# A change to a kernel

A Trainium2 kernel in raw Bass. Each change is traced through the code before it is run; then its result is given, and at the end why.

## The inputs

The reference program's inputs, by name, type and shape:

~~~text
x: float32 [32, 128, 1024]
ctx_4096: float32 [32, 128, 1024]
L0_xattn_Wq: float32 [128, 128]
L0_xattn_bq: float32 [128]
L0_xattn_Wk: float32 [128, 128]
L0_xattn_bk: float32 [128]
L0_xattn_Wv: float32 [128, 128]
L0_xattn_bv: float32 [128]
L0_xattn_Wo: float32 [128, 128]
L0_xattn_bo: float32 [128]
L0_xattn_gn_w: float32 [128]
L0_xattn_gn_b: float32 [128]
L1_xattn_Wq: float32 [1024, 1024]
L1_xattn_Aq: float32 [1024, 16]
L1_xattn_Bq: float32 [16, 1024]
L1_xattn_Wk: float32 [1024, 256]
L1_xattn_Ak: float32 [1024, 16]
L1_xattn_Bk: float32 [16, 256]
L1_xattn_Wv: float32 [1024, 256]
L1_xattn_Av: float32 [1024, 16]
L1_xattn_Bv: float32 [16, 256]
L1_xattn_Wo: float32 [1024, 1024]
L1_xattn_Ao: float32 [1024, 16]
L1_xattn_Bo: float32 [16, 1024]
~~~

## The kernel

This version passes the check below. Parts that the changes do not touch are left out, as marked.

~~~python
from contextlib import ExitStack
import concourse.bass as bass
from concourse import mybir
F32 = mybir.dt.float32
F32R = mybir.dt.float32r
BF16 = mybir.dt.bfloat16
ALU = mybir.AluOpType
ACT = mybir.ActivationFunctionType
AX_X = mybir.AxisListType.X
P = 128
BANK = 512
DMA = 16
def xattn_two_layers(nc, x, ctx_4096, Wq0, bq0, Wk0, bk0, Wv0, bv0, Wo0, bo0, gn_w, gn_b,
                     Wq, Aq, Bq, Wk, Ak, Bk, Wv, Av, Bv, Wo, Ao, Bo, out):
    B, E, L = x.shape
# ... lines 16 to 18 left out
    NC = HID // P
    HALF = HID // 2
    H0, D0 = 8, E // 8
    NH, HD = 32, HID // 32
    NKV = KV // HD
    GROUP = NH // NKV
    GQ = P // HD
    NQ = NKV // GQ
    HEADS = GQ * GROUP
    RING = 3
    HALVES = B * NQ
    GB = 4
    NG = B // GB
    PAIRS = B // 2
    PRODUCTS = 7
# ... lines 34 to 39 left out
    with ExitStack() as ctx:
# ... lines 41 to 55 left out
        q_dram = scratch("q_dram", (HALVES, P, 2, GROUP * P))
        lse_dram = scratch("lse_dram", (NG, P, 2, P))
        v_dram = scratch("v_dram", (B, P, KV))
        wo_dram = scratch("wo_dram", (4, P, GROUP, BANK))
# ... lines 60 to 93 left out
        columns = sb("columns", [P, 5])
        bq_col, bv_col, bo_col, gnw_col, gnb_col = (columns[:, i:i + 1] for i in range(5))
# ... lines 96 to 122 left out
        SCORE_ROWS, STACK_ROWS, LSE_ROWS = slice(0, 3 * HD), slice(0, 3 * HD + 2), slice(3 * HD, 3 * HD + 2)
        BOTH_ROWS, THIRD_ROWS = slice(0, 2 * HD), slice(2 * HD, 3 * HD)
        PIECE = 2 * GROUP * BANK * 4
# ... lines 126 to 130 left out
        q_stack = [sb(f"q_stack{i}", [3 * HD + 2, GQ, GROUP, P], F32R) for i in range(RING)]
# ... lines 132 to 135 left out
        op = {0: sb("op0", [P, 2, GROUP, P], F32R)}
        last_place = at[0]
        op[1] = sb("op1", [P, 2, GROUP, P], F32R)
        maxes = sb("maxes", [P, GB * GB * NQ, GQ, GROUP])
        sums = sb("sums", [P, GB * GB * NQ, GQ, GROUP])
# ... lines 141 to 150 left out
        def tile_at(name, place, dtype=F32):
            at[0] = place
            return sb(name, [P, GROUP, BANK], dtype)
        w_blk = [tile_at(f"w_blk{i}", block_place[i]) for i in range(4)]
        w_sum = {m: tile_at(f"w_sum{m}", place) for m, place in sum_place.items()}
# ... lines 156 to 158 left out
        wo = [[tile_at(f"wo{m}_{part}", place[m], F32R) for part, place in enumerate((hi_place, lo_place))]
              for m in range(PRODUCTS)]
        at[0] = hT_place + PIECE
        for m in range(2, 6):
            op[m] = sb(f"op{m}", [P, 2, GROUP, P], F32R)
# ... lines 164 to 166 left out
        h_blk = [sb(f"h_blk{i}", [P, BANK]) for i in range(2)]
        lse_rows = sb("lse_rows", [P, 1, 2, P])
        at[0] = q_place + 4 * 2 * GB * 2 * P
        op[6] = sb("op6", [P, 2, GROUP, P], F32R)
        h_blk += [sb(f"h_blk{i}", [P, BANK]) for i in (2, 3)]
# ... lines 172 to 177 left out
        S = {n: ctx.enter_context(nc.semaphore(n)) for n in (
# ... lines 179 to 186 left out
            "st1_mm", "dev", "nm", "st2", "st2_mm", "ve", "pow", "gsc", "gbi", "h", "kv_mm",
            "kv", "kv_keys", "kT_mm", "kT_hi", "kT", "h_out0", "h_out1", "kv_out0", "kv_out1", "stack_ones",
            "h_in0", "h_in1", "hT_mm", "hT_hi", "hT_lo", "q_mm", "q_hi", "q_lo", "q_out0", "q_out1",
            *(f"score_in{i}" for i in range(4)),
            "score_keys0", "score_keys1", *(f"again_in{i}" for i in range(4)), "rows_in0", "rows_in1", "v_in0", "v_in1", "sc_mm", "max", "neg", "exp",
            "ln", "lse", "lse_mm", "lse_hi", "lse_lo", "lse_out0", "lse_out1", "lse_out2", "lse_out3",
            "st_mm", "st_exp", "pv_mm", "c", "comb", "op_hi", "op_lo", "o_mm", "kept", "o",
            "wo_in0", "wo_in1", "wo_in2", "wo_in3", "wo_hi", "wo_lo", "wo_mix",
            "h_blk0", "h_blk1", "h_blk2", "h_blk3", "out0", "out1", "out2", "out3")}
        CONST = {n: i + 1 for i, n in enumerate((
            "zero_kv", "ident_zero", "mask_zero", "ident", "above", "mask", "ones", "avg", "zero_q", "zero_o"))}
        units = [("kv", c, 0) for c in range(NC)]
        units += [("q", c, half) for c in range(NC) for half in range(2)]
        units += [("o", *of) for c in range(GROUP) for of in ((c, 0), (c, 1), (c + GROUP, 1), (c + GROUP, 0))]
        N_UNITS = len(units)
        FIRST_Q, FIRST_O = NC, NC + 2 * NC
        def units_of(b):
            if b < 2:
                return ()
            if b < 5:
                return (FIRST_Q + b - 2,)
            if b < 7:
# ... lines 209 to 214 stand in the diff
            if n < FIRST_O:
                return DMA * ((n - FIRST_Q) // 2 + 1)
            return DMA * NC + DMA * GQ * ((n - FIRST_O) // 2 + 1)
        def raw_piece(n):
            return wkv_raw[:, units[n][1], :] if n < FIRST_Q else w_raw[raw_of(n)][:]
        def prep_parts(n):
            m, c, half = units[n]
            raw = raw_piece(n)
            if m == "kv":
                return raw, wkv_hi[:, c, :], wkv_lo[:, c, :]
            hi, lo = (wq[:, half * GROUP:(half + 1) * GROUP, part, c, :].rearrange(
                "p j (g d) -> p g j d", g=GQ) for part in range(2))
            return raw.rearrange("p (g j d) -> p g j d", g=GQ, j=GROUP), hi, lo
        def raw_out(n):
            return DMA * ((n - FIRST_O) // 2 + 1)
        factors = {"kv": ((Ak, 0, Bk, 0), (Av, R, Bv, KV)), "q": ((Aq, 0, Bq, 0),), "o": ((Ao, 0, Bo, 0),)}
        LORA_IN = {"kv": 8 * DMA, "q": 4 * DMA, "o": 11 * DMA}
        LORA_AT = {"kv": 0, "q": 2, "o": 4}
        small_uses = [(("lora", m, h), "lora_aT", LORA_AT[m] + h + 1) for m in ("kv",) for h in range(2)]
        small_uses += [(("prep", n), "prep_merged", n + 1) for n in range(NC)]
        for b in range(1, B):
# ... lines 236 to 238 left out
            small_uses += [(("prep", n), "prep_merged", n + 1) for n in units_of(b)[-1:]]
# ... lines 240 to 244 left out
        for b in range(B):
            for n in units_of(b)[:-1]:
# ... lines 247 to 253 left out
        END = QUERY_SLOTS + STEP * PAIRS
# ... lines 255 to 261 left out
        SCORE_UNITS = HALVES * GROUP
        score_slot, score_at, log_slot, log_steps = {}, {}, {}, set()
        rest = 0
        for w in range(FIRST_SCORES, END):
# ... lines 266 to 268 left out
            if chunk < len(LOG_GROUPS) and n >= GB * NQ * GROUP * (LOG_GROUPS[chunk][-1] + 1):
# ... lines 270 to 272 left out
                elif i == 0:
                    log_slot[chunk] = w + 7
                    log_steps.add(pair)
# ... lines 276 to 279 left out
            elif w < QUERY_SLOTS:
# ... lines 281 to 305 left out
        turn_freed = {}
        last_in = {}
        for i in range(2 * B):
            turn_freed[i] = last_in.get(turn_bank(i), -1) + 1
            last_in[turn_bank(i)] = i
        def score_half(n):
            group, of = divmod(n // GQ, GB * NQ)
            q, b = divmod(of, GB)
            return NQ * (GB * group + b) + q
        def score_bank(n):
            return bank(5 + n % 3 if score_slot[n] < LAST_EARLY else 6 + n % 2)
        EARLY_SCORES = sum(w < LAST_EARLY for w in score_slot.values())
        score_freed = {}
        last_in = {}
        for n in range(SCORE_UNITS):
            where = 5 + n % 3 if n < EARLY_SCORES else 6 + n % 2
            score_freed[n] = last_in.get(where, -1) + 1
            last_in[where] = n
        def again_bank(n):
            return bank(4 + n % 2)
        def out_bank(pair, m):
            if pair == PAIRS - 1 and m > 2:
# ... lines 328 to 333 stand in the diff
        last_in = {}
        for n in range(SCORE_UNITS):
            score_place[n] = n % 8 if score_slot[n - n % 2] < FIRST_STACK_LAST else n % GROUP
            place_freed[n] = last_in.get(score_place[n], -1) + 1
            last_in[score_place[n]] = n
        TWO_STACKS = sum(score_slot[n - n % 2] < FIRST_STACK_LAST for n in score_slot)
        def place_in(n):
            return 2 * DMA * (sum(score_place[e] == score_place[n] for e in range(0, n, 2)) + 1)
        def again_stack(k):
            return q_stack[2 - k % 2]
        def queries_out(k):
            b, q = divmod(k, NQ)
            return (NC * (b // GB) + GROUP * q + GROUP) // 2 - 1
        WO_LOADS = {QUERY_SLOTS + w: i for i, w in enumerate((-31, -28, -23, -18))}
        WO_UPPER = {}
        for m, halves in enumerate(((-24, -23), (-11, -10), (-7, -6), (-3, -2), (0, 1), (4, 5), (8, 9))):
            for half, w in enumerate(halves):
                WO_UPPER.setdefault(QUERY_SLOTS + w, []).append((m, half))
        WO_LOWER = {}
        for m, halves in enumerate(((-18, -17), (-8, -7), (-4, -3), (-2, -1), (6, 7), (8, 9), (10, 11))):
            for half, w in enumerate(halves):
                WO_LOWER.setdefault(QUERY_SLOTS + w, []).append((m, half))
# ... lines 356 to 365 left out
        for n in range(0, HALVES * GQ, 2):
            if n >= 2 * GQ:
                w = again_slot(n + 1 - 2 * GQ) + 1
            elif n >= GQ:
# ... lines 370 to 380 left out
        def log_columns(chunk):
            first = LOG_GROUPS[chunk][0] % GB * GB * NQ
            return slice(first, first + GB * NQ * len(LOG_GROUPS[chunk]))
        def hT_tile(i):
            b, half = divmod(i, 2)
            return [hT[(b // GB + 1) % 2][:, b % GB // 2, part, GROUP * half:GROUP * (half + 1), b % 2 * P:(b % 2 + 1) * P]
                    for part in range(2)]
        def turned(i):
            return bank(turn_bank(i)).rearrange("p (c n) -> p c n", c=GROUP)
# ... lines 390 to 393 left out
        def tensor_program(pe):
# ... lines 395 to 411 left out
            def stack_lora(m, half):
                pe.wait_ge(S[f"lora_stack_{m}"], 3)
                if m != "kv" and half == 1:
                    pe.wait_ge(S["lora_aT"], LORA_AT[m] + 1)
                ps = small_bank("lora", m, half)
                for c in range(4):
                    t = pe.transpose(ps[:, c * P:(c + 1) * P], lora_a3[m][:, 4 * half + c, :], ident[:])
                t.then_inc(S["lora_turn"], 1)
# ... lines 420 to 440 left out
            def gram_products(b):
# ... lines 442 to 444 left out
                if units_of(b - 1)[:-1]:
                    pe.wait_ge(S["prep_merged"], units_of(b - 1)[0] + 1)
                if b - 1 in STACKED:
                    pe.wait_ge(S["lora_aT"], LORA_AT[STACKED[b - 1]] + 2)
# ... lines 449 to 454 left out
            def kv_products(b, chunks):
                for c in chunks:
# ... lines 457 to 521 left out
            def turn_h(i):
# ... lines 523 to 525 left out
                elif i < 2:
                    pe.wait_ge(S["yT_lo"], 2 * B)
                elif turn_bank(i) == 3:
# ... lines 529 to 533 left out
                for c in range(GROUP):
                    m = pe.transpose(bank(turn_bank(i))[:, c * P:(c + 1) * P],
                                     h_in[b % 2][:, (GROUP * half + c) * P:(GROUP * half + c + 1) * P], ident[:])
                m.then_inc(S["hT_mm"], 1)
            def project_first(w):
# ... lines 539 to 545 left out
                for c in range(quarter % 2 * GROUP, quarter % 2 * GROUP + GROUP):
                    for part, of in ((0, 0), (1, 0), (0, 1)):
                        m = pe.matmul(bank(u)[:, 2 * both * P:2 * (both + 1) * P], wq[:, u, part, c, :], hT[1][:, both, of, c, :],
                                      start=c == 0 and part == 0 and of == 0, stop=c == NC - 1 and of == 1)
                if both and quarter % 2:
                    m.then_inc(S["q_mm"], 1)
            def project_q(w):
# ... lines 553 to 557 left out
                for c in (2 * quarter, 2 * quarter + 1):
                    for part, of in ((0, 0), (1, 0), (0, 1)):
                        m = pe.matmul(bank(u % 2).rearrange("p (a n) -> p a n", a=2), wq[:, block, part, c, :],
                                      hT[(group + 1) % 2][:, :, of, c, :],
                                      start=c == 0 and part == 0 and of == 0, stop=c == NC - 1 and of == 1)
                if quarter == 3:
                    m.then_inc(S["q_mm"], 1)
            def project_o(pair, m, part):
                done = READS * pair
                if part == 0:
                    pe.wait_ge(S["op_lo"], PRODUCTS * pair + m + 1)
                    if pair == 0:
                        pe.wait_ge(S["wo_lo"], 2 * (m + 1))
                    if m == 0:
                        if pair:
                            pe.wait_ge(S["o"], done - 4)
                        else:
                            pe.wait_ge(S["hT_lo"], 2 * B)
                    elif m == 1:
                        if pair:
                            pe.wait_ge(S["o"], done - 1)
                        else:
                            pe.wait_ge(S["q_lo"], NC * NG - 1)
                    elif m == 2:
                        if pair:
                            pe.wait_ge(S["o"], done)
                        else:
                            pe.wait_ge(S["q_lo"], NC * NG)
                    elif pair == PAIRS - 1:
                        if m < 5:
                            pe.wait_ge(S["st_exp"], HALVES * GQ)
                        else:
                            pe.wait_ge(S["exp"], GQ * SCORE_UNITS)
                    elif m == 3:
                        pe.wait_ge(S["o"], done + 2)
                    elif m < 6:
# ... lines 594 to 603 stand in the diff
                k, g = divmod(n, GQ)
                place = score_place[n]
                if n == 0:
                    pe.wait_ge(S["h"], B)
                    pe.wait_ge(S["kT"], B)
                    pe.wait_ge(S["ve"], B)
                if g == 0:
                    pe.wait_ge(S[f"score_keys{k % 2}"], 2 * DMA * (k // 2 + 1))
                if n % 2 == 0:
                    pe.wait_ge(S[f"score_in{place // 2}"], place_in(n))
                if score_freed[n]:
                    pe.wait_ge(S["exp"], GQ * score_freed[n])
                for j in range(GROUP):
                    m = pe.matmul(score_bank(n)[:, j * P:(j + 1) * P], q_stack[place // GQ][SCORE_ROWS, g, j, :],
                                  k_stack[SCORE_ROWS, k % 2, g, :], start=True, stop=True)
                m.then_inc(S["sc_mm"], 1)
            def turn_log(chunk):
                before = sum(len(groups) for groups in LOG_GROUPS[:chunk])
                columns = log_columns(chunk)
                pe.wait_ge(S["lse"], chunk + 1)
                if chunk >= 2:
                    pe.wait_ge(S["c"], sum(w <= log_slot[chunk] + LOG_TURN for w in context_at))
                elif chunk:
# ... lines 627 to 629 left out
                for i in range(len(LOG_GROUPS[chunk])):
                    first = columns.start + i * GB * NQ
# ... lines 632 to 666 left out
            for half in range(2):
                stack_lora("kv", half)
# ... lines 669 to 690 left out
            for b in range(1, B):
# ... lines 692 to 698 left out
                if b in STACKED:
                    stack_lora(STACKED[b], 0)
# ... lines 701 to 704 left out
                for n in units_of(b)[:-1]:
# ... lines 706 to 710 left out
                if b in STACKED:
                    stack_lora(STACKED[b], 1)
# ... lines 713 to 721 left out
                for n in units_of(b)[-1:]:
# ... lines 723 to 727 left out
            for w in range(END):
# ... lines 729 to 734 left out
                elif w < QUERY_SLOTS:
# ... lines 736 to 753 left out
        def scalar_program(act):
            def stack_lora(m, half):
                act.wait_ge(S["lora_turn"], LORA_AT[m] + half + 1)
                act.copy(lora_aT[m][:, half * BANK:(half + 1) * BANK], small["lora", m, half]).then_inc(S["lora_hi"], 1)
# ... lines 758 to 768 left out
            def prep_round(n):
                raw, hi, lo = prep_parts(n)
                if n == FIRST_Q:
                    act.wait_ge(S["lora_b_lo"], 2)
                    act.wait_ge(S["lora_aT"], LORA_AT["q"] + 2)
                    act.wait_ge(S["wkv_lo_pool"], NC // 2)
                    act.wait_ge(S["wkv_lo_dve"], NC // 2)
                act.wait_ge(S["prep_merged"], n + 1)
                act.copy(hi, raw).then_inc(S["prep_hi"], 1)
            def out_hi(m, half):
                of = slice(2 * half, 2 * half + 2)
# ... lines 780 to 785 left out
                act.copy(wo[m][0][:, of, :], wo_raw[m][:, of, :]).then_inc(S["wo_hi"], 1)
# ... lines 787 to 823 left out
            def evacuate_n1(b):
                if b:
                    act.wait_ge(S["mix_mm"], b)
                act.wait_ge(S["n1_mm"], b + 1)
                act.copy(n1[:], small["n1", b][:, 0:P]).then_inc(S["n1"], 1)
# ... lines 829 to 851 left out
            def exponents(n):
# ... lines 853 to 858 left out
                for j in range(GROUP):
# ... lines 860 to 862 left out
            def logarithms(chunk):
                part = sums[:, log_columns(chunk), :, :].rearrange("p h g j -> p (h g j)")
                act.wait_ge(S["exp"], GQ * GROUP * GB * NQ * (LOG_GROUPS[chunk][-1] + 1))
# ... lines 866 to 875 left out
            def evacuate_context(k):
                if k == 0:
                    act.wait_ge(S["hT_mm"], 2 * B)
                if k >= 4:
                    act.wait_ge(S["comb"], 4 * (k // 4 - 1) + (1, 4, 3, 2)[k % 4])
                    act.wait_ge(S["op_lo"], PRODUCTS * (k // 4 - 1) + (5, 6, 4, 7)[k % 4])
                    if k % 4 == 2:
                        act.wait_ge(S["o"], READS * (k // 4 - 1) + 3)
                act.wait_ge(S["pv_mm"], k + 1)
                act.copy(c_sb[:, k % 4, :], bank(3)).then_inc(S["c"], 1)
            def keep_product(pair):
                act.wait_ge(S["op_lo"], PRODUCTS * pair + 4)
                act.wait_ge(S["o_mm"], PRODUCTS * pair + 1)
                act.copy(c_sb[:, 2, :], out_bank(pair, 0)).then_inc(S["kept"], 1)
# ... lines 890 to 893 left out
            for half in range(2):
                stack_lora("kv", half)
# ... lines 896 to 899 left out
            prep_round(0)
            begin_gram(0)
            turn_layer0()
            prep_round(1)
            prep_round(2)
            split_x(0)
            softmax0(0)
            prep_round(3)
            evacuate_n1(0)
            prep_round(4)
            round_mix(0)
            round_yT(1, 0)
            prep_round(5)
            round_yT(1, 1)
            prep_round(6)
            prep_round(7)
            sum_y(1)
            evacuate_kv(0)
            for b in range(1, B):
                last = b == B - 1
                if b == 1:
                    begin_gram(b)
                    split_x(b)
                else:
                    split_x(b)
                    begin_gram(b)
                scale_bias(b)
                if b in STACKED:
                    stack_lora(STACKED[b], 0)
                if b - 1 in STACKED:
                    round_factor(STACKED[b - 1])
                if units_of(b - 1) and units_of(b - 1)[-1] < FIRST_O:
                    prep_round(units_of(b - 1)[-1])
                round_yT(b + 1, 0)
                softmax0(b)
                if last:
# ... lines 936 to 944 stand in the diff
                if last:
                    round_hT(2)
# ... lines 947 to 954 stand in the diff
            for w in range(END + 1):
                for n in again_at.get(w - 1, ()):
                    probabilities(n)
                if w - 1 in context_at:
                    evacuate_context(context_at[w - 1])
                pair, i = step_of(w)
                if 0 <= pair < PAIRS and i == 2:
                    keep_product(pair)
                if w - 1 in turn_at and turn_at[w - 1] < 8:
                    round_hT(turn_at[w - 1])
                if w == 4:
                    write_h(B - 1)
                for part in WO_UPPER.get(w, ()):
                    out_hi(*part)
                if w in log_at:
                    logarithms(log_at[w])
                if w in score_at:
                    exponents(score_at[w])
        def vector_program(dve):
            def stack_lora(m, half):
                ps = small["lora", m, half]
                dst = lora_aT[m][:, half * BANK:(half + 1) * BANK]
                dve.wait_ge(S["lora_hi"], LORA_AT[m] + half + 1)
                dve.tensor_tensor(dst[32:64, :], ps[32:64, :], f32(dst[32:64, :]), ALU.subtract).then_inc(S["lora_aT"], 1)
            def rest_factor(m, half):
                of = slice(half * BANK, (half + 1) * BANK)
                dve.wait_ge(S["lora_b_hi"], 2 + (m == "o"))
                dve.tensor_tensor(lora_b[m][64:96, of], lora_b3[m][64:96, of], f32(lora_b[m][64:96, of]),
                                  ALU.subtract).then_inc(S["lora_b_lo"], 1)
# ... lines 984 to 989 left out
            def prep_merge(n):
# ... lines 991 to 997 left out
                dve.scalar_tensor_tensor(raw, small["prep", n], LORA_SCALE, raw, ALU.mult, ALU.add).then_inc(S["prep_merged"], 1)
            def begin_gram(b):
# ... lines 1000 to 1002 left out
                dve.tensor_tensor(gram[:], bank(3)[:, 0:P], gram_mixed[:], ALU.add).then_inc(S["gram_h"], 1)
            def finish_gram(b):
                dve.wait_ge(S["gram_h"], b + 1)
                dve.wait_ge(S["gram_turn"], b + 1)
                dve.tensor_tensor(gram[:], small["gram", b][:, 0:P], gram[:], ALU.add).then_inc(S["gram"], 1)
            def evacuate_t1(b):
                dve.wait_ge(S["ysum"], b + 1)
                dve.wait_ge(S["t1_mm"], b + 1)
                dve.scalar_tensor_tensor(t1[:], bqk[:, 1, :], y_sum[:, b % 2:b % 2 + 1], small["t1", b][:, 0:P],
                                         ALU.mult, ALU.add).then_inc(S["t1"], 1)
            def partition_stats(b):
# ... lines 1014 to 1020 left out
                dve.tensor_scalar(st, mv[:, 0:1], xbias, None, ALU.add).then_inc(S["st"], 1)
            def deviation(b):
# ... lines 1023 to 1027 left out
                dve.tensor_scalar(st2, dev, dev, mv[:, 1:2], ALU.mult, ALU.add).then_inc(S["st2"], 1)
            def norm_factors(b):
# ... lines 1030 to 1032 left out
                dve.tensor_scalar(ve, small["st2", b][:, 0:1], EPS, None, ALU.add).then_inc(S["ve"], 1)
            def norm_scale(b):
# ... lines 1035 to 1038 left out
                dve.tensor_scalar(gbi, nm, gsc, gnb_col, ALU.mult, ALU.add).then_inc(S["gbi"], 1)
            def softmax0_begin(b):
# ... lines 1041 to 1045 left out
                dve.scalar_tensor_tensor(att[:], small["s", b][:, 0:P], SCORE0, score_bias[:],
                                         ALU.mult, ALU.add).then_inc(S["s_sb"], 1)
# ... lines 1048 to 1056 left out
            def add_mix(b):
                ps = small["mix", b]
                dve.wait_ge(S["mix_mm"], b + 1)
                dve.tensor_tensor(mix[:], ps[:, 0:P], ident[:], ALU.add).then_inc(S["mix"], 1)
                dve.tensor_tensor(xbias, ps[:, P:P + 1], bo_col, ALU.add).then_inc(S["xbias"], 1)
# ... lines 1062 to 1080 left out
            def split_q(u):
                pair, of = divmod(u, 2)
                hi, lo = (q_part[pair % 2][:, part, :, of, :] for part in range(2))
# ... lines 1084 to 1089 left out
                if pair >= 2 and of == 0:
# ... lines 1091 to 1095 left out
            def maxima(n):
# ... lines 1097 to 1103 left out
                dve.tensor_reduce(largest, score_bank(n).rearrange("p (j t) -> p j t", j=GROUP), AX_X,
# ... lines 1105 to 1109 left out
            def log_sums(chunk):
                part, top = (t[:, log_columns(chunk), :, :].rearrange("p h g j -> p (h g j)") for t in (sums, maxes))
                dve.wait_ge(S["max"], GROUP * GB * NQ * (LOG_GROUPS[chunk][-1] + 1))
                dve.wait_ge(S["ln"], chunk + 1)
                dve.scalar_tensor_tensor(top, part, 1.0 / SCORE1, top, ALU.mult, ALU.add).then_inc(S["lse"], 1)
            def log_split(chunk):
# ... lines 1116 to 1121 left out
                elif chunk:
# ... lines 1123 to 1127 left out
            def out_lo(m, half):
                of = slice(2 * half, 2 * half + 2)
# ... lines 1130 to 1132 left out
                dve.tensor_tensor(wo[m][1][:, of, :], wo_raw[m][:, of, :], f32(wo[m][0][:, of, :]),
                                  ALU.subtract).then_inc(S["wo_lo"], 1)
            def split_op(pair, m):
# ... lines 1136 to 1141 left out
                if pair:
                    dve.wait_ge(S["o_mm"], PRODUCTS * (pair - 1) + m + 1)
                elif m == 1:
                    dve.wait_ge(S["lse_out1"], DMA)
                elif m == 6:
                    dve.wait_ge(S["q_out1"], 2 * DMA * NC * NG // 4)
                elif m:
                    dve.wait_ge(S["q_mm"], NC * NG)
                dve.tensor_scalar(op_part(m, 0), tile, 1.0, None, ALU.mult).then_inc(S["op_hi"], 1)
                dve.wait_ge(S["op_hi"], PRODUCTS * pair + m + 1)
                dve.tensor_tensor(op_part(m, 1), tile, f32(op_part(m, 0)), ALU.subtract).then_inc(S["op_lo"], 1)
            def combine(pair, which):
                a11, a12, a21, a22 = (c_sb[:, i, :] for i in range(4))
                if which == 1:
                    dve.wait_ge(S["c"], 4 * pair + 4)
                    dve.wait_ge(S["op_lo"], PRODUCTS * pair + 1)
                    dve.tensor_tensor(a11, a11, a21, ALU.subtract).then_inc(S["comb"], 1)
                elif which == 2:
                    if pair == 0:
                        dve.wait_ge(S["q_out0"], 2 * DMA * NC * NG // 4)
                    else:
                        dve.wait_ge(S["o"], READS * (pair - 1) + 9)
                    dve.wait_ge(S["comb"], 4 * pair + 1)
                    dve.tensor_tensor(s2_sb[:], a22, a11, ALU.subtract).then_inc(S["comb"], 1)
                elif which == 3:
                    dve.wait_ge(S["comb"], 4 * pair + 2)
                    dve.tensor_tensor(a21, a21, a22, ALU.add).then_inc(S["comb"], 1)
                else:
                    dve.wait_ge(S["op_lo"], PRODUCTS * pair + 2)
                    dve.wait_ge(S["comb"], 4 * pair + 3)
                    dve.tensor_tensor(a12, a12, s2_sb[:], ALU.subtract).then_inc(S["comb"], 1)
            def add_out(pair, which):
                def to(block, *terms):
                    dve.tensor_tensor(block[:], *terms, ALU.add).then_inc(S["o"], 1)
                done, products = READS * pair, PRODUCTS * pair
                m1, m2, m3, m4, m5, m6 = (out_bank(pair, m) for m in range(1, PRODUCTS))
                dve.wait_ge(S["o_mm"], products + {1: 1, 2: 2, 3: 3, 4: 3, 5: 4, 6: 4, 7: 5, 8: 5, 9: 5, 10: 6, 11: 7}[which])
                if which == 1:
                    dve.wait_ge(S["h_blk0"], DMA * (pair + 1))
                    dve.wait_ge(S["kept"], pair + 1)
                    to(h_blk[0], c_sb[:, 2, :], h_blk[0][:])
                elif which == 2:
                    dve.wait_ge(S["o"], done + 1)
                    to(h_blk[0], m1, h_blk[0][:])
                elif which == 3:
                    dve.wait_ge(S["op_lo"], products + 3)
                    dve.wait_ge(S["comb"], 4 * (pair + 1))
                    to(s2_sb, m2, c_sb[:, 2, :])
                elif which == 4:
                    dve.wait_ge(S["h_blk1"], DMA * (pair + 1))
                    dve.wait_ge(S["o"], done + 3)
                    to(h_blk[1], s2_sb[:], h_blk[1][:])
                elif which == 5:
                    dve.wait_ge(S["h_blk2"], DMA * (pair + 1))
                    to(h_blk[2], m3, h_blk[2][:])
                elif which == 6:
                    dve.wait_ge(S["o"], done + 4)
                    to(h_blk[1], m3, h_blk[1][:])
                elif which == 7:
                    dve.wait_ge(S["o"], done + 4)
                    to(s2_sb, m4, s2_sb[:])
                elif which == 8:
                    dve.wait_ge(S["o"], done + 7)
                    to(h_blk[2], s2_sb[:], h_blk[2][:])
                elif which == 9:
                    dve.wait_ge(S["h_blk3"], DMA * (pair + 1))
                    dve.wait_ge(S["o"], done + 7)
                    to(h_blk[3], s2_sb[:], h_blk[3][:])
# ... lines 1210 to 1218 stand in the diff
                dve.tensor_scalar(lora_a3["kv"][:, :, 32 * q:32 * q + 2 * R], lora_a["kv"][:, :, 0:2 * R], 1.0, None,
                                  ALU.mult).then_inc(S["lora_stack_kv"], 1)
            dve.wait_ge(S["lora_b_hi"], 1)
            dve.tensor_tensor(lora_b["kv"][64:96, :], lora_b3["kv"][64:96, :], f32(lora_b["kv"][64:96, :]),
                              ALU.subtract).then_inc(S["lora_stack_kv"], 1)
            def prep_lower(n):
                raw, hi, lo = prep_parts(n)
                dve.wait_ge(S["prep_hi"], n + 1)
                dve.tensor_tensor(lo, raw, f32(hi), ALU.subtract).then_inc(S["wkv_lo_dve"], 1)
            rest_yT(0, 0)
            for half in range(2):
                stack_lora("kv", half)
            rest_yT(0, 1)
            prep_merge(0)
            dve.wait_ge(S["const"], CONST["mask"])
            dve.wait_ge(S["bias_in"], 3 * DMA)
            dve.tensor_scalar(bq_scaled[:], bq_col, SCORE0 * L, None, ALU.mult).then_inc(S["bq_scaled"], 1)
            dve.wait_ge(S["bqk"], 1)
            dve.wait_ge(S["bq_scaled"], 1)
            dve.scalar_tensor_tensor(score_bias[:], bqk[:, 1, :], bq_scaled[:], score_bias[:],
                                     ALU.mult, ALU.add).then_inc(S["score_bias"], 1)
            prep_merge(1)
# ... lines 1241 to 1253 left out
            rest_mix(0)
            prep_lower(3)
            rest_yT(1, 0)
            prep_merge(7)
            prep_lower(5)
            rest_yT(1, 1)
            prep_lower(7)
            for b in range(1, B):
                partition_stats(b - 1)
                begin_gram(b)
                finish_gram(b)
                deviation(b - 1)
                evacuate_t1(b)
                norm_factors(b - 1)
                if b in STACKED:
                    stack_lora(STACKED[b], 0)
                softmax0_begin(b)
                norm_scale(b - 1)
                rest_yT(b + 1, 0)
                softmax0_end(b)
                for n in units_of(b)[:-1]:
# ... lines 1275 to 1285 stand in the diff
                if last:
# ... lines 1287 to 1292 stand in the diff
                for n in units_of(b)[-1:]:
                    prep_merge(n)
                if last:
                    split_hT(3)
            rest_kT(B - 1)
            partition_stats(B - 1)
            for w in range(END + 1):
                if w in score_at:
                    maxima(score_at[w])
                if w - 1 in turn_at:
                    split_hT(turn_at[w - 1])
                if w == 2:
                    deviation(B - 1)
                if w == 3:
                    norm_factors(B - 1)
                if w == 4:
                    norm_scale(B - 1)
                if w == 6:
                    split_q(0)
                if w % 4 == 0 and 8 <= w <= QUERY_SLOTS:
                    split_q(w // 4 - 1)
                chunk = log_chunk(w, LOG_ADD)
# ... lines 1315 to 1324 left out
                if 0 <= pair < PAIRS:
# ... lines 1326 to 1343 left out
                if -1 <= pair < PAIRS - 1:
# ... lines 1345 to 1348 left out
        def gpsimd_program(pool):
# ... lines 1350 to 1373 left out
            def out_sum(made, a, b):
                for c in range(GROUP):
                    done = pool.tensor_tensor(made[:, c, :], a[:, c, :], b[:, c, :], ALU.subtract)
                done.then_inc(S["wo_mix"], 1)
# ... lines 1378 to 1390 left out
                pool.wait_ge(S["q_mm"], used + 4)
                pool.wait_ge(S["wo_mix"], 3)
                out_sum(w_sum[6], b21, w_sum[2])
            def power(b):
                pool.wait_ge(S["ve"], b + 1)
                pool.tensor_tensor(rstd, ve, minus_half[:], ALU.pow).then_inc(S["pow"], 1)
            def stack_lora(m):
                stack = S[f"lora_stack_{m}"]
                pool.wait_ge(S["const"], CONST[f"zero_{m}"])
                pool.wait_ge(S[f"lora_in_{m}"], LORA_IN[m])
                for q in range(3):
                    pool.tensor_scalar(lora_a3[m][:, :, 32 * q:32 * q + R], lora_a[m][:, :, 0:R], 1.0, None,
                                       ALU.mult).then_inc(stack, 1)
            def lower_x(b):
                pool.wait_ge(S["x_hi"], b + 1)
                pool.tensor_tensor(x_lo[:], x_in[b % 2][:], f32(x_hi[:]), ALU.subtract).then_inc(S["x_lo"], 1)
            prep_rest(0)
            prep_rest(2)
            pool.wait_ge(S["att"], 1)
            lower_x(0)
            prep_rest(4)
            prep_rest(6)
# ... lines 1413 to 1421 stand in the diff
                    prep_rest(n)
            power(B - 1)
            pool.wait_ge(S["prep_mm"], N_UNITS)
            pool.wait_ge(S["h"], B)
            pool.memset(k_stack[LSE_ROWS, :, :, :].bitcast(F32), -1.0).then_inc(S["stack_ones"], 1)
            pool.wait_ge(S["stack_ones"], 1)
            out_weights()
        def sync_program(sp):
            def load_lora_a(m):
                for a, first, b, col in factors[m]:
                    if m == "o":
                        rows = a.rearrange("(q g j d) r -> q g d j r", q=NQ, g=GQ, j=GROUP)
                        for q in range(NQ):
                            for g in range(GQ):
                                sp.dma_start(lora_a[m][g * HD:(g + 1) * HD, q * GROUP:(q + 1) * GROUP, first:first + R],
                                             rows[q, g]).then_inc(S["lora_in_o"], DMA)
                    else:
                        sp.dma_start(lora_a[m][:, :, first:first + R],
                                     a.rearrange("(c p) r -> p c r", p=P)).then_inc(S[f"lora_in_{m}"], DMA)
            def load_lora_b(m):
                sp.wait_ge(S["const"], CONST[f"zero_{m}"])
                for a, first, b, col in factors[m]:
# ... lines 1444 to 1460 left out
            def load_raw(n):
# ... lines 1462 to 1464 left out
                of = slice(half * BANK, (half + 1) * BANK)
# ... lines 1466 to 1468 left out
                elif n >= FIRST_O + 2:
                    sp.wait_ge(S[f"wo_out{i}"], raw_out(n - 2))
                if m == "q":
                    sp.dma_start(w_raw[i][:], Wq[c * P:(c + 1) * P, of]).then_inc(S[f"w_raw{i}"], DMA)
                else:
                    rows = Wo.rearrange("(q g j d) n -> q j g d n", q=NQ, g=GQ, j=GROUP)[c // GROUP, c % GROUP]
                    for g in range(GQ):
                        sp.dma_start(w_raw[i][g * HD:(g + 1) * HD, :], rows[g, :, of]).then_inc(S[f"w_raw{i}"], DMA)
            def finish_unit(n):
                m, c, half = units[n]
                if m == "o":
                    sp.wait_ge(S["prep_merged"], n + 1)
                    sp.dma_start(wo_dram[(n - FIRST_O) % 4, :, c % GROUP, :], w_raw[raw_of(n)][:]).then_inc(
                        S[f"wo_out{raw_of(n)}"], DMA)
                    load_raw(n + 1)
                elif n + 2 <= FIRST_O:
# ... lines 1485 to 1499 left out
            def put_q(pair):
                group, of = divmod(pair, NC // 2)
                q, j = divmod(2 * of, GROUP)
# ... lines 1503 to 1512 left out
            def load_keys(place, k, done):
                sp.dma_start(f32(k_stack[BOTH_ROWS, place, :, :]).rearrange("r g t -> r (g t)"),
                             k_dram[k, 0].unsqueeze(1).to_broadcast([HD, 2, GQ * P])).then_inc(done, DMA)
                sp.dma_start(f32(k_stack[THIRD_ROWS, place, :, :]).rearrange("r g t -> r (g t)"),
                             k_dram[k, 1]).then_inc(done, DMA)
# ... lines 1518 to 1525 left out
            def load_stack(stack, k, g, done):
                places = f32(stack[:, g:g + 2, :, :]).rearrange("r g j n -> r g (j n)")
                rows = q_dram[k, g * HD:(g + 2) * HD].rearrange("(g d) a n -> g d a n", g=2)
                sp.dma_start(places[BOTH_ROWS], rows.rearrange("g d a n -> (d a) g n")).then_inc(done, DMA)
                sp.dma_start(places[THIRD_ROWS], rows[:, :, 0, :].rearrange("g d n -> d g n")).then_inc(done, DMA)
# ... lines 1531 to 1541 left out
            def load_again(n):
# ... lines 1543 to 1545 left out
                elif n >= GQ:
# ... lines 1547 to 1550 left out
            def load_rows(k):
                group, of = divmod(k, GB * NQ)
# ... lines 1553 to 1557 left out
                sp.dma_start(f32(again_stack(k)[LSE_ROWS, :, :, :]).rearrange("a g j n -> a (g j) n"),
                             lse_dram[group, of * HEADS:(of + 1) * HEADS].rearrange("r a n -> a r n")).then_inc(
# ... lines 1560 to 1566 left out
            def put_log(chunk):
                groups = LOG_GROUPS[chunk]
                tile = lse_rows if chunk >= 2 else lse_first
                sp.wait_ge(S["lse_lo"], chunk + 1)
                sp.dma_start(lse_dram[groups[0]:groups[-1] + 1].rearrange("e p a n -> p e a n"),
                             tile[:, 0:len(groups), :, :]).then_inc(S[f"lse_out{chunk}"], DMA)
            def load_wo(i):
                for tile in range(2):
                    sp.wait_ge(S[f"wo_out{tile}"], raw_out(N_UNITS - 2 + tile))
                sp.wait_ge(S["q_mm"], NC * (NG - 1))
                sp.dma_start(w_blk[i][:], wo_dram[i]).then_inc(S[f"wo_in{i}"], DMA)
            def block_of(pair, i):
                return 2 * pair + i // 2, slice((0, 1, 1, 0)[i] * BANK, ((0, 1, 1, 0)[i] + 1) * BANK)
            def load_block(pair, i):
                if pair >= PAIRS:
                    return
                b, of = block_of(pair, i)
                if pair:
                    sp.wait_ge(S[f"out{i}"], DMA * pair)
                else:
                    sp.wait_ge(S[f"q_out{i // 2}"], 2 * DMA * NC * NG // 4)
                sp.dma_start(h_blk[i][:], h_dram[b][:, of]).then_inc(S[f"h_blk{i}"], DMA)
# ... lines 1589 to 1595 stand in the diff
            def load_wkv(i):
                chunks = slice(i * NC // 2, (i + 1) * NC // 2)
                sp.dma_start(wkv_raw[:, chunks, 0:KV],
                             Wk.rearrange("(c p) n -> p c n", p=P)[:, chunks, :]).then_inc(S[f"wkv_in{i}"], DMA)
                sp.dma_start(wkv_raw[:, chunks, KV:2 * KV],
                             Wv.rearrange("(c p) n -> p c n", p=P)[:, chunks, :]).then_inc(S[f"wkv_in{i}"], DMA)
            for row, src in ((0, bq0), (1, bk0)):
                sp.dma_start(bias_rows[:, row, :], src.rearrange("(a n) -> a n", a=1)).then_inc(S["bias_in"], DMA)
            sp.dma_start(bq_col, bq0.rearrange("(n a) -> n a", a=1)).then_inc(S["bias_in"], DMA)
            load_wkv(0)
            for i, src in enumerate((Wq0, Wk0, Wo0)):
                sp.dma_start(w0_raw[:, i, :], src).then_inc(S["w0_in"], DMA)
            load_wkv(1)
            load_x(0)
            sp.dma_start(wv0[:], Wv0).then_inc(S["cols_in"], DMA)
            for col, src in ((bv_col, bv0), (bo_col, bo0), (gnw_col, gn_w), (gnb_col, gn_b)):
                sp.dma_start(col, src.rearrange("(n a) -> n a", a=1)).then_inc(S["cols_in"], DMA)
            load_y(1)
            load_lora_a("q")
            load_lora_b("q")
            load_raw(FIRST_Q)
            load_raw(FIRST_Q + 1)
            load_lora_a("o")
            load_lora_b("o")
            for b in range(B):
# ... lines 1621 to 1626 left out
                if b and units_of(b - 1):
                    finish_unit(units_of(b - 1)[-1])
# ... lines 1629 to 1635 left out
                for n in units_of(b)[:-1]:
                    finish_unit(n)
            write_kv(B - 1)
            for w in range(END + 2):
# ... lines 1640 to 1666 left out
                    load_wo(WO_LOADS[w])
                if w == QUERY_SLOTS - 2:
                    load_block(0, 0)
                    load_block(0, 1)
                if w == QUERY_SLOTS + 3:
                    load_block(0, 2)
                    load_block(0, 3)
                if 0 <= pair < PAIRS:
                    if i == 5:
                        write_block(pair, 0)
                    if i == 10:
                        load_block(pair + 1, 0)
                    if i == 12:
                        write_block(pair, 2)
                    if i == 14:
                        write_block(pair, 1)
                    if i == 15:
                        load_block(pair + 1, 2)
                if 0 < pair <= PAIRS:
                    if i == 1:
                        write_block(pair - 1, 3)
                        load_block(pair, 1)
# ... lines 1689 to 1695 stand in the diff
                tensor_program(eng)
            @block.scalar
            def _(eng):
                scalar_program(eng)
            @block.vector
            def _(eng):
                vector_program(eng)
            @block.gpsimd
            def _(eng):
                gpsimd_program(eng)
            @block.sync
            def _(eng):
                sync_program(eng)
_INS = ["x", "ctx_4096",
        "L0_xattn_Wq", "L0_xattn_bq", "L0_xattn_Wk", "L0_xattn_bk", "L0_xattn_Wv", "L0_xattn_bv",
        "L0_xattn_Wo", "L0_xattn_bo", "L0_xattn_gn_w", "L0_xattn_gn_b",
        "L1_xattn_Wq", "L1_xattn_Aq", "L1_xattn_Bq", "L1_xattn_Wk", "L1_xattn_Ak", "L1_xattn_Bk",
        "L1_xattn_Wv", "L1_xattn_Av", "L1_xattn_Bv", "L1_xattn_Wo", "L1_xattn_Ao", "L1_xattn_Bo"]
def kernel(**inputs):
    import numpy as np
    import concourse.bacc as bacc
    from concourse.bass_utils import run_bass_kernel_spmd
# ... lines 1718 to 1728 left out
~~~

## The check

Each version is built for the chip and then run in the instruction-level simulator with its race detector on. The run must end, and the outputs must be finite and agree with the reference within bounds. A version can fail by a data race, a semaphore race, a deadlock, NaN or inf, wrong values, a read of memory that it has not written, or a refusal by the build. The simulator fills memory that was never written with NaN and refuses most reads of bytes that still belong to an earlier tile.

## Change 1, to the kernel above

~~~diff
--- before.py
+++ after.py
@@ -209,6 +209,7 @@
                 return (FIRST_Q + 2 * b - 7, FIRST_Q + 2 * b - 6)
             return (FIRST_Q + b,)
         STACKED = {1: "q", 3: "o"}
+        FACTOR_END = 8
         def raw_of(n):
             return (n - FIRST_Q) % 2
         def raw_in(n):
@@ -328,6 +329,7 @@
                 return bank(m + 1)
             return bank(2 if m in (0, 4) else (m in (2, 5)) ^ (pair % 2))
         READS = 11
+        LAST_PRODUCT = (PAIRS - 1, PRODUCTS - 1)
         BLOCK_DONE = (2, 10, 8, 11)
         FIRST_STACK_LAST = LAST_EARLY - 4
         score_place, place_freed = {}, {}
@@ -594,10 +596,16 @@
                         pe.wait_ge(S["o"], done + 3)
                     else:
                         pe.wait_ge(S["o"], done + 6)
-                for c in (2 * part, 2 * part + 1):
+                if (pair, m) == LAST_PRODUCT:
+                    chunks, columns = range(GROUP), slice(part * 2 * P, (part + 1) * 2 * P)
+                else:
+                    chunks, columns = (2 * part, 2 * part + 1), slice(0, 4 * P)
+                for c in chunks:
                     for of, w in ((0, 0), (0, 1), (1, 0)):
-                        mm = pe.matmul(out_bank(pair, m), op[m][:, of, c, :], wo[m][w][:, c, :],
+                        mm = pe.matmul(out_bank(pair, m)[:, columns], op[m][:, of, c, :], wo[m][w][:, c, columns],
                                        start=c == 0 and of == 0 and w == 0, stop=c == GROUP - 1 and of == 1)
+                if part == 0 and (pair, m) == LAST_PRODUCT:
+                    mm.then_inc(S["o_mm"], 1)
                 if part == 1:
                     mm.then_inc(S["o_mm"], 1)
             def scores(n):
@@ -936,9 +944,11 @@
                     round_hT(0)
                 write_h(b - 1)
                 round_yT(b + 1, 1)
+                evacuate_n1(b)
                 if b in STACKED:
                     stack_lora(STACKED[b], 1)
-                evacuate_n1(b)
+                for n in units_of(b)[:-1]:
+                    prep_round(n)
                 if last:
                     round_hT(1)
                 round_mix(b)
@@ -947,8 +957,6 @@
                 evacuate_kv(b)
                 evacuate_kT(b - 1)
                 sum_y(b + 1)
-                for n in units_of(b)[:-1]:
-                    prep_round(n)
                 if last:
                     round_hT(3)
             evacuate_kT(B - 1)
@@ -1210,9 +1218,15 @@
                 elif which == 10:
                     dve.wait_ge(S["o"], done + 6)
                     to(h_blk[1], m5, h_blk[1][:])
+                elif pair < PAIRS - 1:
+                    dve.wait_ge(S["o"], done + 9)
+                    to(h_blk[3], m6, h_blk[3][:])
                 else:
                     dve.wait_ge(S["o"], done + 9)
-                    to(h_blk[3], m6, h_blk[3][:])
+                    for half in range(2):
+                        columns = slice(half * 2 * P, (half + 1) * 2 * P)
+                        dve.wait_ge(S["o_mm"], products + 7 + half)
+                        dve.tensor_tensor(h_blk[3][:, columns], m6[:, columns], h_blk[3][:, columns], ALU.add).then_inc(S["o"], 1)
             dve.wait_ge(S["const"], CONST["zero_kv"])
             dve.wait_ge(S["lora_in_kv"], LORA_IN["kv"])
             for q in range(3):
@@ -1275,11 +1289,11 @@
                     prep_merge(n)
                 if b - 1 in STACKED:
                     rest_factor(STACKED[b - 1], 0)
+                if b == FACTOR_END:
+                    rest_factor("o", 1)
                 rest_yT(b + 1, 1)
-                if b in STACKED:
-                    stack_lora(STACKED[b], 1)
-                if b - 1 in STACKED:
-                    rest_factor(STACKED[b - 1], 1)
+                if b - 1 in STACKED and STACKED[b - 1] == "q":
+                    rest_factor("q", 1)
                 last = b == B - 1
                 if last:
                     split_hT(0)
@@ -1287,6 +1301,8 @@
                     split_hT(1)
                 add_mix(b)
                 rest_mix(b)
+                if b in STACKED:
+                    stack_lora(STACKED[b], 1)
                 if last:
                     split_hT(2)
                 rest_kT(b - 1)
@@ -1413,9 +1429,12 @@
             stack_lora("q")
             for b in range(1, B):
                 lower_x(b)
+                if units_of(b - 1)[:-1]:
+                    power(b - 1)
                 if units_of(b - 1) and units_of(b - 1)[-1] < FIRST_O:
                     prep_rest(units_of(b - 1)[-1])
-                power(b - 1)
+                if not units_of(b - 1)[:-1]:
+                    power(b - 1)
                 if b == 1:
                     stack_lora("o")
                 for n in units_of(b)[:-1]:
@@ -1589,7 +1608,12 @@
             def write_block(pair, i):
                 b, of = block_of(pair, i)
                 sp.wait_ge(S["o"], READS * pair + BLOCK_DONE[i])
-                sp.dma_start(out[b][:, of], h_blk[i][:]).then_inc(S[f"out{i}"], DMA)
+                if pair < PAIRS - 1 or i < 3:
+                    sp.dma_start(out[b][:, of], h_blk[i][:]).then_inc(S[f"out{i}"], DMA)
+                else:
+                    sp.dma_start(out[b][:, of][:, 0:2 * P], h_blk[i][:, 0:2 * P]).then_inc(S[f"out{i}"], DMA)
+                    sp.wait_ge(S["o"], READS * PAIRS + 1)
+                    sp.dma_start(out[b][:, of][:, 2 * P:4 * P], h_blk[i][:, 2 * P:4 * P]).then_inc(S[f"out{i}"], DMA)
             load_lora_a("kv")
             load_y(0)
             load_lora_b("kv")
@@ -1689,7 +1713,7 @@
                     if i == 6:
                         load_block(pair, 3)
             for i in range(4):
-                sp.wait_ge(S[f"out{i}"], DMA * PAIRS)
+                sp.wait_ge(S[f"out{i}"], DMA * (PAIRS + (i == 3)))
         with nc.Block() as block:
             @block.tensor
             def _(eng):
~~~

### Trace

1. Hunks in order.
 - `FACTOR_END = 8` and `LAST_PRODUCT = (PAIRS - 1, PRODUCTS - 1)`: constants.
 - `project_o`: the last product of the last pair is split by columns instead of by chunks, with a second `o_mm` increment. It touches `out_bank(pair, 6)`, `op[6]`, `wo[6]`.
 - ACT: `evacuate_n1(b)` goes before `stack_lora(.., 1)`, and `prep_round` of `units_of(b)[:-1]` goes before `round_mix`.
 - DVE `add_out` 11: for the last pair, two half-width adds into `h_blk[3]`, with waits on `o_mm`, each incrementing `o`.
 - DVE: `rest_factor("o", 1)` moves to b = 8; `stack_lora(.., 1)` moves behind `rest_mix(b)`.
 - Pool: `power(b - 1)` goes before `prep_rest` in some rounds.
 - SP: the last `write_block(.., 3)` becomes two DMAs, and the final wait on `out3` becomes `DMA * (PAIRS + 1)`.

2. Unit numbers. `units_of` gives () for b < 2, one unit for b = 2..4, two for b = 5 and 6, then `(FIRST_Q + b,)`. With the indexing implied by 4-chunk groups and NC = 8, FIRST_Q = 8 and FIRST_O = 24. So b = 2 handles 8, b = 5 handles (11, 12), b = 6 handles (13, 14), b = 15 handles 23, and b = 16 handles the first "o" unit, 24.

3. Is `lora_b_lo` still counted right? `rest_factor("q", 0)` and `("q", 1)` run at b = 2, giving 2. ACT's `prep_round(8)` runs at b = 3 and waits `S["lora_b_lo"], 2`, which is met by those two. `("o", 0)` at b = 4 gives 3, and `("o", 1)` at b = 8 gives 4. The first "o" unit comes at b = 16, so the factor is ready. Its own wait is `lora_b_hi` 3, raised by ACT's `round_factor("o")` at b = 4. The PE's wait on the count stands in left-out lines. No fault is shown.

4. Can the moved `stack_lora(.., 1)` close a cycle at b = 1 or 3? DVE waits `lora_hi` for LORA_AT + 2. ACT raises that after `evacuate_n1(b)`, which waits `n1_mm` b + 1 and `mix_mm` b. On the PE, half 1 waits `lora_aT` for LORA_AT + 1, which half 0 raised earlier. The shown PE wait for the final count is in `gram_products(b)`: `if b - 1 in STACKED: pe.wait_ge(S["lora_aT"], ... + 2)`. This suggests that the LoRA turn borrows the gram bank rather than the n1 or mix bank. DVE now raises the count after `add_mix(b)`, so a cycle would need the PE to run `gram_products(b + 1)` ahead of the mix of b. The lines that place it are left out, so nothing printed shows a cycle.

5. ACT `prep_round(11)` at b = 5 needs `prep_merged` 12. DVE's `prep_merge(11)` stands before `rest_yT(b + 1, 1)` and `add_mix(b)`, so it does not depend on ACT's later `round_mix`. Unit 10 was rounded earlier in the same round through `units_of(4)[-1]`, so `prep_hi` keeps the order 10, 11, 12. Unit 12 follows at b = 6. This closes.

6. Pool at b = 6 now runs `power(5)` before `prep_rest(12)`. `power(5)` waits `ve` 6, raised in DVE's `norm_factors(5)`. That stands before `prep_merge(13)`, which is the next DVE use of raw data. Raw 13 is reloaded after unit 11, not 12. The moved `power` therefore does not wait on work behind it in the shown lines. At b = 5, `units_of(4)[:-1]` is empty, so the old order holds.

7. Arithmetic of the column split. Part 0 takes chunks 0..3 and columns 0:256, with `start` only at c = 0, of = 0, w = 0 and twelve matmuls. Part 1 does the same for 256:512. Does part 1's `start` damage part 0's sums? The Trainium skill's PSUM page says the flag clears written bits over the bank and not data, and part 0's group is already complete. Only one group is open at a time. The values survive. The operands `wo[6][w][:, c, columns]` and `op[6][:, of, c, :]` were ready under the part 0 waits (`op_lo`, and `wo_lo` during pair 0). Widths agree at 256.

8. Counts. Before the last product, `o_mm` is products + 6. Part 0 makes it products + 7 and part 1 products + 8. DVE's table gives 7 for which = 11, then the loop waits products + 7 and products + 8. `split_op` waits at most PRODUCTS * (PAIRS - 2) + 7, so the extra increment reaches nobody else. DVE raises `o` to READS * PAIRS and then READS * PAIRS + 1. SP waits `READS * pair + 11` = READS * PAIRS for columns 0:256, then READS * PAIRS + 1 for the rest. Both DMAs raise `out3`, and only the full total DMA * (PAIRS + 1) is waited for, so no partial count is trusted. The two adds write disjoint columns of `h_blk[3]`, and the prior writer is add 9, ordered by `S["o"], done + 9`.

9. What does the PE do while DVE makes the first add? For m > 2 in the last pair, `out_bank` returns `bank(m + 1)`, so m = 6 gives bank 7 for both parts. DVE is released by part 0's `mm.then_inc(S["o_mm"], 1)` and reads `m6[:, 0:256]`, which is bank 7 on all 128 partitions. The PE's next part is `project_o(.., 6, 1)`. Every wait in the function stands under `if part == 0`, so nothing in part 1 waits on DVE. It issues twelve matmuls writing `bank(7)[:, 256:512]`.

10. Is disjointness of columns enough? The skill's PSUM page says no: a TensorE write and a VectorE read in the same bank and quadrant collide even on disjoint columns. It says the hardware does not arbitrate, and that guarding goes by bank and quadrant, not by address. Both accesses cover all four quadrants. In the old code `o_mm` was raised only after part 1, so bank 7 was quiet when DVE read it.

11. Could another wait separate them? DVE's other conditions for add 11 are `o` done + 9, an earlier add that does not depend on part 1, and `o_mm` products + 7. The second add waits for products + 8, too late to protect the first. Nothing in `project_o` waits for `o` READS * PAIRS. The pair is unordered. Unless DVE is delayed past all twelve matmuls of part 1, the accesses also overlap in time.

12. Weighing. Counts, the output split and the factor reordering close; the LoRA reordering rests partly on unseen PE lines, with no fault shown. The unordered DVE read of bank 7 beside the PE's writes to bank 7 is the fault that the printed lines establish. The values themselves would be correct if the banks did not collide. The forecast is a PSUM bank conflict in the last product; the remaining doubt is whether the checker tracks by bank or by bytes.

Verdict before the run: it fails with a data race (chance of passing: 30 in 100).

### Result

The version failed with a data race.

~~~text
PsumBankConflict: PSUM bank conflict (core 0): DVE READ(bank3) and the earlier PE WRITE(bank3) both use PSUM bank 7, partitions 0-31, and nothing orders them: the earlier instruction is PE instruction #6657 and engine DVE is only synchronized with PE instructions through #6645.
Prior Instruction I-9571 :  PE Matmult out=[dt.float32@bank3_set+768:[[1024, 128], [1, 256]]] in=[dt.float32r@wo6_0_146_set+1792:[[2048, 128], [1, 256]], dt.float32r@op6_156_set+896:[[1024, 128], [1, 128]]] start_tensor_calc=False stop_tensor_calc=True tile_size=(128, 128) tile_position=(0, 0)  update:S[o_mm]++1
Current Instruction I-18264 : DVE TensorTensor wait:S[o_mm]>=112 out=[dt.float32@h_blk3_158_set:[[512, 128], [1, 256]]] in=[dt.float32@bank3_set+512:[[1024, 128], [1, 256]], dt.float32@h_blk3_158_set:[[512, 128], [1, 256]]] op=AluOpType.add  update:S[o]++1
~~~

## Trying a fix

Steps 9 and 10 found this fault. The message's DVE add, on `o_mm` >= 112, reads columns 0:256 of PSUM bank 7; PE #6657 writes 256:512. Part 1 needs another bank: bank 2, product 0's, is free once `kept` reaches PAIRS, preserving the overlap.

~~~diff
--- before.py
+++ after.py
@@ -597,11 +597,15 @@
                     else:
                         pe.wait_ge(S["o"], done + 6)
+                target = out_bank(pair, m)
                 if (pair, m) == LAST_PRODUCT:
                     chunks, columns = range(GROUP), slice(part * 2 * P, (part + 1) * 2 * P)
+                    if part == 1:
+                        pe.wait_ge(S["kept"], PAIRS)
+                        target = out_bank(pair, 0)
                 else:
                     chunks, columns = (2 * part, 2 * part + 1), slice(0, 4 * P)
                 for c in chunks:
                     for of, w in ((0, 0), (0, 1), (1, 0)):
-                        mm = pe.matmul(out_bank(pair, m)[:, columns], op[m][:, of, c, :], wo[m][w][:, c, columns],
+                        mm = pe.matmul(target[:, columns], op[m][:, of, c, :], wo[m][w][:, c, columns],
                                        start=c == 0 and of == 0 and w == 0, stop=c == GROUP - 1 and of == 1)
                 if part == 0 and (pair, m) == LAST_PRODUCT:
@@ -1227,5 +1231,6 @@
                         columns = slice(half * 2 * P, (half + 1) * 2 * P)
                         dve.wait_ge(S["o_mm"], products + 7 + half)
-                        dve.tensor_tensor(h_blk[3][:, columns], m6[:, columns], h_blk[3][:, columns], ALU.add).then_inc(S["o"], 1)
+                        product = (m6, out_bank(pair, 0))[half]
+                        dve.tensor_tensor(h_blk[3][:, columns], product[:, columns], h_blk[3][:, columns], ALU.add).then_inc(S["o"], 1)
             dve.wait_ge(S["const"], CONST["zero_kv"])
             dve.wait_ge(S["lora_in_kv"], LORA_IN["kv"])
~~~

The first add reads bank 7 while part 1 fills bank 2; the second add reads bank 2 after `o_mm` products + 8. The new wait is for ACT's `keep_product`, which needs only product 0 and `op_lo` + 4, both earlier than part 1, so no cycle is likely. No count changes. Remaining risks are a left-out user of bank 2 late in the run and a fault in the output halves that this stop hid. Chance of passing: 90 in 100.

The patched version passed the check.

The run confirms that the two halves no longer meet in one bank and that the wait on `kept` closes no cycle; it used the simulator, and the patched version was not run on a chip. The patch cures the fault, adds one wait and leaves DVE's first add free to run beside part 1, as the change intended. No left-out late user of bank 2 showed. The moved hunks passed only together.

## Why change 1 failed

The deciding rule, from the message and the PSUM page of the Trainium skill, is that a PE write and a DVE access to one bank and quadrant must be ordered, whatever the columns. Before the change the one `o_mm` increment after part 1 protected bank 7. A chip would be harmed where the accesses overlap in time: the skill gives `PSUM_COLLISION` and mostly wrong data for a colliding read (not run).

The trace in hindsight. The cause was reached in steps 9 to 11: step 9 found part 1 without a wait, step 10 applied the bank rule, and step 11 found no other order. Step 4 partly rested on a guess about which bank the LoRA turn borrows, with the PE lines left out. The patched version keeps that reordering, so it closes no cycle there. Step 12's doubt, "whether the checker tracks by bank or by bytes", is settled: it goes by bank and partitions. The trace named no second fault, and none showed.

To carry over. When one PSUM result is split by columns so that the reader can start early, check that the later matmuls write another bank, write only quadrants that the reader does not touch, or wait for that read, since disjoint columns of one bank and quadrant still collide. If they move to another bank, check that the last use of that bank by another engine is waited for.
